# A change to a kernel

A Trainium2 kernel in raw Bass. Each change is traced through the code before it is run; then its result is given, and at the end why.

## The inputs

From the reference program:

~~~python
kernel_name = 'mk_conv_seq_d4_conv_nchw384_r2_b30434'
~~~

The reference program's inputs, by name, type and shape:

~~~text
x: float32 [2, 192, 112, 112]
L0_conv_qkv_w: float32 [192, 576]
L0_conv_proj_w: float32 [192, 192]
L0_conv_proj_b: float32 [192]
L0_conv_ln1_g: float32 [192]
L0_conv_ln1_b: float32 [192]
L0_conv_ln2_g: float32 [192]
L0_conv_ln2_b: float32 [192]
L0_conv_fc1_w: float32 [192, 768]
L0_conv_fc1_b: float32 [768]
L0_conv_fc2_w: float32 [768, 192]
L0_conv_fc2_b: float32 [192]
L1_conv_fusion_w: float32 [192, 384]
L1_conv_fusion_b: float32 [192]
L1_conv_ln_w: float32 [192]
L1_conv_ln_b: float32 [192]
L2_conv_dw_w: float32 [192, 1, 7, 7]
L2_conv_dw_b: float32 [192]
L2_conv_ln_w: float32 [192]
L2_conv_ln_b: float32 [192]
L2_conv_w1: float32 [192, 768]
L2_conv_b1: float32 [768]
L2_conv_grn_gamma: float32 [768]
L2_conv_grn_beta: float32 [768]
L2_conv_w2: float32 [768, 192]
L2_conv_b2: float32 [192]
L3_conv_w_lk: float32 [192, 1, 13, 13]
L3_conv_w_b0: float32 [192, 1, 5, 5]
L3_conv_w_b1: float32 [192, 1, 7, 7]
L3_conv_w_b2: float32 [192, 1, 7, 7]
L3_conv_w_b3: float32 [192, 1, 3, 3]
L3_conv_w_b4: float32 [192, 1, 3, 3]
L3_conv_w_b5: float32 [192, 1, 3, 3]
L3_conv_bn_gamma: float32 [7, 192]
L3_conv_bn_beta: float32 [7, 192]
L3_conv_bn_mean: float32 [7, 192]
L3_conv_bn_var: float32 [7, 192]
~~~

## The kernel

This version passes the check below. Parts that the changes do not touch are left out, as marked.

~~~python
import concourse.bass as bass
# ... lines 2 to 7 stand in the diff
C = 192
KC = 2
CH = C // KC
HID = 4 * C
MC = HID // 128
IMG, BY, BX = 2, 14, 7
HW = 112
PER = BY * BX
NB = IMG * PER
NS = IMG * BY
NH, HD = 8, 24
ROW = HW * 8
KW = 13
GP = 40
GROWS = 32
GSZ = GROWS * GP
GRUN = 24 * GP
GR0 = 9
GC0 = (9, 1)
GWRAP = 33
WRAPC = 6
# ... lines 29 to 34 stand in the diff
    def n(self):
        return self.g * self.unroll + self.j
    def upto(self, k):
# ... lines 38 to 41 left out
    def reached(self, k):
        return not self.fixed or self.n >= k
    def inside(self, count):
        return not self.fixed or 0 <= self.n < count
    def buf(self, ring):
        return self.j % ring
    def turn(self, ring):
        return self.g * (self.unroll // ring) + self.j // ring
def run_steps(eng, count, unroll, head, lag, body):
    assert (count - head) % unroll == 0
    for j in range(head):
        body(Step(0, j, unroll))
    with eng.Fori(0, (count - head) // unroll) as g:
        for j in range(unroll):
            body(Step(g, head + j, unroll))
    for j in range(count, count + lag):
        body(Step(0, j, unroll))
def at_hand(eng, value):
    return value if isinstance(value, int) else eng.snap(eng.to_reg(value))
def view(ap, dims, shift=0):
# ... lines 62 to 72 stand in the diff
        return [self.sem(f"{name}{i}") for i in range(n)]
def prepare(nc, a, d, stack):
    s = Scope(nc, "prep", stack)
    taps = ["w_lk", "w_b0", "w_b1", "w_b2", "w_b3", "w_b4", "w_b5"]
# ... lines 77 to 83 left out
    half = s.sb("half", [CH, KC, 7])
    shift = s.sb("shift", [CH, KC, 7])
    bias = s.sb("bias", [CH, KC])
    zrow = s.sb("zrow", [CH, KC, HW])
    padded = [[s.sb(f"pad{i}{h}", [CH, KC, GSZ]) for h in range(2)] for i in range(2)]
    loaded, var_ok, inv_ok, zeroed, built, biased, stored, chain, cleared = (
        s.sem(x) for x in ("loaded", "var_ok", "inv_ok", "zeroed", "built", "biased", "stored", "chain", "cleared"))
# ... lines 91 to 125 left out
            def then(ins):
                done[0] += 1
                ins.then_inc(chain, 1)
                dve.wait_ge(chain, done[0])
# ... lines 130 to 152 left out
def attention(nc, a, d, X, PS, stack):
    s = Scope(nc, "att", stack)
    XR, XB = 4, 12
# ... lines 156 to 158 left out
    gb = s.sb("gb", [CH, 2, KC])
# ... lines 160 to 163 left out
    mv = s.sb("mv", [128, 4, 2])
    ve = s.sb("ve", [128, 2])
    rs = s.sb("rs", [128, 4])
    mhalf = s.sb("mhalf", [128, 1])
# ... lines 168 to 182 left out
    psT = PS[0:CH, 7, 0:256]
# ... lines 184 to 187 left out
    wloaded, ready, loaded = s.sem("wloaded"), s.sem("ready"), s.sems("loaded", XR)
# ... lines 189 to 193 left out
    HEAD, LAG, U = 16, 9, 12
    with nc.Block() as block:
# ... lines 196 to 207 left out
            def body(t):
                if t.reached(XR):
                    sp.wait_ge(q["xn_ready"], t.n - XR + 1)
                    sp.wait_ge(q["xpb_ready"], t.n - XR + 1)
                sp.dma_start(x[:, t.buf(XR), :], d["x"][bass.ds(t.n, 1)].rearrange("o p c -> (o p) c")).then_inc(loaded[t.buf(XR)], 16)
# ... lines 213 to 228 left out
                    nc.gpsimd.tensor_scalar(ve[:, t.buf(2):t.buf(2) + 1], mv[:, t.buf(4), 1:2], 1e-5, None, ALU.add).then_inc(q["var_ok"], 1)
# ... lines 230 to 232 left out
                    nc.gpsimd.tensor_tensor(rs[:, t.buf(4):t.buf(4) + 1], ve[:, t.buf(2):t.buf(2) + 1], mhalf[:, :], ALU.pow).then_inc(q["rstd"], 1)
# ... lines 234 to 258 left out
                    nc.vector.tensor_tensor(at(X, b.n), psPJ, xpb[:, b.buf(XB), :], ALU.add).then_inc(q["resid"], 1)
# ... lines 260 to 332 left out
        def _(pe):
            pe.wait_ge(wloaded, 16 * 13)
            pe.wait_ge(ready, READY)
            def body(t):
# ... lines 337 to 411 left out
                if b.inside(NB):
                    pe.wait_ge(q["probs"], b.n + 1)
                    if b.reached(1):
                        pe.wait_ge(q["pt_ready"], b.n)
                    for hp in range(4):
                        last = nc.tensor.transpose(psPT[:, hp * 128:hp * 128 + 128], p[:, b.buf(4), hp * 128:hp * 128 + 128], ident[:, :])
# ... lines 418 to 426 stand in the diff
        self.st = s.sb("st", [128, 2, 6])
# ... lines 428 to 471 stand in the diff
        if b.reached(2):
            dve.wait_ge(q["xt"], b.n - 1)
        nc.vector.tensor_scalar(self.xn[:, b.buf(2), :], at(self.X, b.n), self.mv[:, b.buf(2), 0:1], self.rs[:, b.buf(2):b.buf(2) + 1],
                                ALU.subtract, ALU.mult).then_inc(q["xn_ready"], 1)
    def transpose(self, pe, b):
        nc, q = self.nc, self.q
        pe.wait_ge(q["xn_ready"], b.n + 1)
        if b.reached(1):
            pe.wait_ge(q["h_ready"], b.n)
# ... lines 481 to 530 stand in the diff
                    for j in range(2):
                        t = g * 2 + (j + img * BY)
                        sp.wait_ge(q["strip_ready"], t * BX + BX)
# ... lines 534 to 538 left out
        def _(pool):
            n.constants(pool)
            pool.wait_ge(q["w2loaded"], 32)
            def body(t):
# ... lines 543 to 553 stand in the diff
                    pool.wait_ge(q["w2loaded"], 32)
                    pool.wait_ge(q["x1_ready"], reached)
                    nc.gpsimd.tensor_copy(at(X, b.n), x1[:, b.buf(2), :]).then_inc(q["kept"], 1)
# ... lines 557 to 581 stand in the diff
                    if b.reached(2 * BX) and b.buf(BX) == 0:
                        act.wait_ge(stored[b.buf(2 * BX) // BX], b.turn(2 * BX) * 16)
                    for k in range(KC):
# ... lines 585 to 603 stand in the diff
                    pe.wait_ge(q["x1_ready"], b.n + 1)
                    if b.reached(1):
                        pe.wait_ge(q["strip_ready"], b.n)
                    for k in range(KC):
                        last = nc.tensor.transpose(psT1[:, k * 128:(k + 1) * 128], x1[:, b.buf(2), k * CH:(k + 1) * CH], n.ident[:, :])
                    last.then_inc(q["x1t"], 1)
                b = t.back(2)
                if b.inside(NB):
# ... lines 612 to 625 stand in the diff
    s = Scope(nc, "sobel", stack)
    wf = s.sb("wf", [CH, 2 * KC, C])
    row = s.sb("row", [128, 3, C])
# ... lines 629 to 635 left out
    mv = s.sb("mv", [128, BX, 2])
    ve = s.sb("ve", [128, BX])
    rs = s.sb("rs", [128, BX])
    mhalf = s.sb("mhalf", [128, BX])
    loaded = s.sems("loaded", KC)
    q = {x: s.sem(x) for x in ("wloaded", "ready", "dx", "sm1", "sm2", "sx1", "sx2", "sy", "fused", "f", "stats", "aggr", "var_ok",
                               "rstd", "scaled", "normed", "gelu", "added", "stored")}
    U, HEAD, LAG = 2, 2, 1
# ... lines 644 to 649 left out
    with nc.Block() as block:
# ... lines 651 to 656 left out
            def load(t, img, r):
                for k in range(KC):
                    if t.reached(1):
                        sp.wait_ge(q["sm2"], t.n * KC + k - KC + 1)
                        sp.wait_ge(q["dx"], t.n * KC + k - KC + 1)
                    sp.dma_start(xin[:, k, :, 1:HW + 1], d["x1"][img, k * CH:(k + 1) * CH, r, :]).then_inc(loaded[k], 16)
# ... lines 663 to 698 left out
                    nc.gpsimd.tensor_scalar(ve[:, :], mv[:, :, 1], 1e-5, None, ALU.add).then_inc(q["var_ok"], 1)
                    pool.wait_ge(q["var_ok"], b.n + 1)
                    nc.gpsimd.tensor_tensor(rs[:, :], ve[:, :], mhalf[:, :], ALU.pow).then_inc(q["rstd"], 1)
# ... lines 702 to 746 left out
                        nc.vector.scalar_tensor_tensor(f[:, j, :], f[:, j, :], mv[:, j, 0:1], row[:, 1, :], ALU.subtract, ALU.mult).then_inc(q["scaled"], 1)
# ... lines 748 to 753 left out
        def _(act):
            def body(t):
                act.wait_ge(q["normed"], t.n * BX + BX)
                nc.scalar.activation(f[:, :, :], f[:, :, :], ACT.Gelu).then_inc(q["gelu"], 1)
            run_steps(act, NS, U, HEAD, 0, body)
        @block.tensor
        def _(pe):
            pe.wait_ge(q["wloaded"], 64)
            def body(t):
                pe.wait_ge(q["sx2"], t.n * KC + KC)
                pe.wait_ge(q["sy"], t.n * KC + KC)
                if t.reached(2):
                    pe.wait_ge(q["f"], t.n * BX - BX)
                for j in range(BX):
                    for e in range(2 * KC):
# ... lines 769 to 775 stand in the diff
    mats = s.sb("mats", [128, R, 2, 24, 16])
    xc = s.sb("xc", [128, R, IMG, BY, BX])
# ... lines 778 to 786 stand in the diff
        return view(raw[:, b.buf(U), 0:1], [[-GP, 24], [-1, 16]], 23 * GP + 15 + 16 * shifted)
    with nc.Block() as block:
        @block.sync
# ... lines 790 to 817 stand in the diff
                        last.then_inc(q["xs_half"], 1)
                last.then_inc(q["xs_ready"], 1)
            run_steps(pool, C, U, HEAD, 0, body)
# ... lines 821 to 858 stand in the diff
                    act.wait_ge(stored[j], 16 * (C // U // 2))
# ... lines 860 to 866 stand in the diff
                pe.wait_ge(q["mats_b"], b.n + 1)
                if b.reached(4):
                    pe.wait_ge(q["result"], b.n - 3)
                src = (xc[:, b.buf(R)], xs[:, b.buf(R)].rearrange("p (i y) x -> p i y x", i=IMG))
                for i, (oy, sh) in enumerate(((0, 0), (0, 1), (-1, 0), (-1, 1), (1, 0), (1, 1))):
                    ylo, yhi = max(0, -oy), BY - max(0, oy)
                    m = mats[:, b.buf(R), sh, 8 * (1 - oy):8 * (1 - oy) + 8, :].rearrange("p r c -> p (r c)")
# ... lines 874 to 895 stand in the diff
        @block.gpsimd
        def _(pool):
            n.constants(pool)
# ... lines 899 to 951 stand in the diff
    ones = s.sb("ones", [128, 128])
    phalf = s.sb("phalf", [128, IMG, MC])
    tot = s.sb("tot", [128, IMG, MC])
    gx = s.sb("gx", [128, IMG, MC])
    mean = s.sb("mean", [128, IMG])
# ... lines 957 to 963 stand in the diff
            sp.dma_start(w2[:, :, :], a["L2_conv_w2"].rearrange("(m p) n -> p m n", m=MC)).then_inc(g["loaded"], 16)
            sp.dma_start(gbv[:, 0, :], a["L2_conv_grn_gamma"].rearrange("(m p) -> p m", m=MC)).then_inc(g["loaded"], 16)
            sp.dma_start(gbv[:, 1, :], a["L2_conv_grn_beta"].rearrange("(m p) -> p m", m=MC)).then_inc(g["loaded"], 16)
            sp.dma_start(b2[:, :], a["L2_conv_b2"].partition_broadcast(128)).then_inc(g["loaded"], 16)
        @block.gpsimd
        def _(pool):
            nc.gpsimd.memset(ones[:, :], 1.0).then_inc(g["ready"], 1)
            nc.gpsimd.memset(phalf[:, :, :], 0.5).then_inc(g["ready"], 1)
            pool.wait_ge(g["ready"], 2)
            pool.wait_ge(g["tot"], 1)
            nc.gpsimd.tensor_tensor(gx[:, :, :], tot[:, :, :], phalf[:, :, :], ALU.pow).then_inc(g["gx"], 1)
        @block.tensor
        def _(pe):
            pe.wait_ge(g["gx"], 1)
            nc.tensor.matmul(psM, ones[:, :], gx[:, :, :].rearrange("p i m -> p (i m)"), start=True, stop=True).then_inc(g["sums"], 1)
            pe.wait_ge(g["loaded"], 64)
            pe.wait_ge(g["beta"], 1)
            for m in range(MC):
                last = nc.tensor.matmul(psC, beta[:, m, :], w2[:, m, :], start=(m == 0), stop=(m == MC - 1))
            last.then_inc(g["const"], 1)
        @block.vector
        def _(dve):
            done = [0]
            def then(ins):
                done[0] += 1
                ins.then_inc(g["chain"], 1)
                dve.wait_ge(g["chain"], done[0])
            nc.vector.reduce_sum(tot[:, :, :], ss[:, :, :].rearrange("p (i n) m -> p i m n", i=IMG), AX.X).then_inc(g["tot"], 1)
            dve.wait_ge(g["loaded"], 64)
            nc.vector.tensor_copy(beta[:, :, :], view(gbv[:, 1, 0:1], [[1, MC], [0, 128]])).then_inc(g["beta"], 1)
            dve.wait_ge(g["sums"], 1)
            then(nc.vector.reduce_sum(mean[:, :], psM.rearrange("p (i m) -> p i m", i=IMG), AX.X))
            then(nc.vector.tensor_scalar(mean[:, :], mean[:, :], 1.0 / HID, 1e-6, ALU.mult, ALU.add))
            then(nc.vector.reciprocal(mean[:, :], mean[:, :]))
            for i in range(IMG):
# ... lines 999 to 1051 stand in the diff
    d["x2"] = nc.dram_tensor("scratch_x2", [NB, 128, C], F32, kind="Internal").ap()
    d["hid"] = nc.dram_tensor("scratch_hid", [NB, 128, MC, 128], F32, kind="Internal").ap()
    d["taps"] = nc.dram_tensor("scratch_taps", [2, 2, C, GSZ], F32, kind="Internal").ap()
    d["bias"] = nc.dram_tensor("scratch_bias", [C], F32, kind="Internal").ap()
    with ExitStack() as stack:
        stack.enter_context(nc.allow_non_contiguous_dma(reason="vectors of 192 to 768 elements, once"))
        prepare(nc, a, d, stack)
    with ExitStack() as whole:
        whole.enter_context(nc.allow_non_contiguous_dma(reason="vectors of 192 to 768 elements, once"))
        X = whole.enter_context(nc.sbuf_tensor("X", [128, NB, C], F32))
        PS = whole.enter_context(nc.psum_tensor("PS", [128, 8, 512], F32))
        with ExitStack() as stack:
            attention(nc, a, d, X, PS, stack)
        with ExitStack() as stack:
# ... lines 1066 to 1082 stand in the diff
    from concourse.bass_utils import run_bass_kernel_spmd
    nc = bacc.Bacc("TRN2", target_bir_lowering=False, num_devices=1)
    arrays, a = {}, {}
# ... lines 1086 to 1101 left out
~~~

## The check

Each version is built for the chip and then run in the instruction-level simulator with its race detector on. The run must end, and the outputs must be finite and agree with the reference within bounds. A version can fail by a data race, a semaphore race, a deadlock, NaN or inf, wrong values, a read of memory that it has not written, or a refusal by the build. The simulator fills memory that was never written with NaN and refuses most reads of bytes that still belong to an earlier tile.

## Change 1, to the kernel above

~~~diff
--- before.py
+++ after.py
@@ -2,6 +2,7 @@
 from concourse import mybir
 from contextlib import ExitStack
 F32 = mybir.dt.float32
+F32R = mybir.dt.float32r
 ALU = mybir.AluOpType
 ACT = mybir.ActivationFunctionType
 AX = mybir.AxisListType
@@ -29,6 +30,8 @@
 class Step:
     def __init__(self, g, j, unroll):
         self.g, self.j, self.unroll = g, j, unroll
+    def ahead(self, k):
+        return Step(self.g, self.j + k, self.unroll)
     def back(self, lag):
         return Step(self.g, self.j - lag, self.unroll)
     @property
@@ -62,11 +65,22 @@
     return bass.AP(ap.tensor, ap.offset + shift, [list(ap.ap[0])] + [list(d) for d in dims])
 def at(ap, i):
     return ap[:, bass.ds(i, 1)].rearrange("p o c -> p (o c)")
+def as_f32(ap):
+    return ap.bitcast(F32)
+def product(nc, out, lhs, rhs, chunks):
+    for c in range(chunks):
+        (lh, ll), (rh, rl) = lhs(c), rhs(c)
+        nc.tensor.matmul(out, lh, rh, start=(c == 0), stop=False)
+        nc.tensor.matmul(out, lh, rl, start=False, stop=False)
+        last = nc.tensor.matmul(out, ll, rh, start=False, stop=(c == chunks - 1))
+    return last
 class Scope:
     def __init__(self, nc, tag, stack):
         self.nc, self.tag, self.stack = nc, tag, stack
-    def sb(self, name, shape):
-        return self.stack.enter_context(self.nc.sbuf_tensor(f"{self.tag}_{name}", shape, F32))
+    def sb(self, name, shape, dtype=F32):
+        return self.stack.enter_context(self.nc.sbuf_tensor(f"{self.tag}_{name}", shape, dtype))
+    def parts(self, name, shape):
+        return self.sb(name + "_hi", shape, F32R), self.sb(name + "_lo", shape, F32R)
     def sem(self, name):
         return self.nc.alloc_semaphore(f"{self.tag}_{name}")
     def sems(self, name, n):
@@ -418,9 +432,9 @@
                     last.then_inc(q["pt"], 1)
             run_steps(pe, NB, U, HEAD, LAG, body)
 class NormUp:
-    def __init__(self, nc, s, X, PS, eps, hring):
-        self.nc, self.X, self.eps, self.hring = nc, X, eps, hring
-        self.w1 = s.sb("w1", [CH, KC, HID])
+    def __init__(self, nc, s, X, PS, eps):
+        self.nc, self.X, self.eps = nc, X, eps
+        self.w1 = s.parts("w1", [CH, KC, HID])
         self.b1 = s.sb("b1", [128, MC])
         self.gb = s.sb("gb", [CH, 2, KC])
         self.ident = s.sb("ident", [128, 128])
@@ -428,44 +442,62 @@
         self.mv = s.sb("mv", [128, 2, 2])
         self.ve = s.sb("ve", [128, 2])
         self.rs = s.sb("rs", [128, 2])
-        self.mhalf = s.sb("mhalf", [128, 1])
+        self.small = s.sb("small", [128, 2])
         self.xn = s.sb("xn", [128, 2, C])
-        self.h = s.sb("h", [CH, 2, KC, 128])
-        self.hid = s.sb("hid", [128, hring, MC, 128])
+        self.h = s.parts("h", [CH, 2, KC, 128])
         self.psU = [PS[:, 2 * i:2 * i + 2, :].rearrange("p b n -> p (b n)") for i in range(2)]
         self.psT = PS[0:CH, 4, 0:256]
-        self.q = {x: s.sem(x) for x in ("ready", "loaded", "stats", "aggr", "var_ok", "rstd", "xn_ready", "xt", "h_ready", "up", "hid_ready")}
-    def load(self, eng, w, b, g, shift):
-        for dst, src in ((self.w1[:, :, :], w.rearrange("(k p) n -> p k n", k=KC)), (self.b1[:, :], b.rearrange("(m p) -> p m", m=MC)),
+        self.psB = PS[:, 5, 0:MC]
+        self.q = {x: s.sem(x) for x in ("ready", "loaded", "w1_ready", "shift", "scaled", "high", "stats", "aggr", "var_ok", "rstd",
+                                        "xn_ready", "xt", "h_high", "h_ready", "up")}
+    def load(self, eng, raw, w, b, g, shift):
+        for dst, src in ((raw, w.rearrange("(k p) n -> p k n", k=KC)), (self.b1[:, :], b.rearrange("(m p) -> p m", m=MC)),
                          (self.gb[:, 0, :], g.rearrange("(k p) -> p k", k=KC)), (self.gb[:, 1, :], shift.rearrange("(k p) -> p k", k=KC))):
             eng.dma_start(dst, src).then_inc(self.q["loaded"], 16)
     def constants(self, pool):
-        self.nc.gpsimd.memset(self.mhalf[:, :], -0.5).then_inc(self.q["ready"], 1)
+        self.nc.gpsimd.memset(self.small[:, 0:1], self.eps).then_inc(self.q["ready"], 1)
+        self.nc.gpsimd.memset(self.small[:, 1:2], -0.5).then_inc(self.q["ready"], 1)
         self.nc.gpsimd.memset(self.ident[:, :], 0.0).then_inc(self.q["ready"], 1)
-        pool.wait_ge(self.q["ready"], 2)
+        pool.wait_ge(self.q["ready"], 3)
         self.nc.gpsimd.affine_select(out=self.ident[:, :], in_=self.ident[:, :], compare_op=ALU.not_equal, fill=1.0, base=0,
                                      pattern=[[-1, 128]], channel_multiplier=1).then_inc(self.q["ready"], 1)
-    def wait_weights(self, eng):
-        eng.wait_ge(self.q["loaded"], 16 * 4)
-        eng.wait_ge(self.q["ready"], 3)
+        pool.wait_ge(self.q["ready"], 4)
+    def shift_bias(self, pe, raw):
+        pe.wait_ge(self.q["loaded"], 16 * 4)
+        for m in range(MC):
+            for k in range(KC):
+                last = self.nc.tensor.matmul(self.psB[:, m:m + 1], raw[:, k, m * 128:(m + 1) * 128], self.gb[:, 1, k:k + 1],
+                                             start=(k == 0), stop=(k == KC - 1))
+        last.then_inc(self.q["shift"], 1)
+        pe.wait_ge(self.q["ready"], 4)
+        pe.wait_ge(self.q["w1_ready"], 2)
+    def weights(self, dve, raw):
+        nc, q = self.nc, self.q
+        dve.wait_ge(q["shift"], 1)
+        nc.vector.tensor_tensor(self.b1[:, :], self.b1[:, :], self.psB, ALU.add).then_inc(q["w1_ready"], 1)
+        for k in range(KC):
+            nc.vector.tensor_scalar(raw[:, k, :], raw[:, k, :], self.gb[:, 0, k:k + 1], None, ALU.mult).then_inc(q["scaled"], 1)
+        dve.wait_ge(q["scaled"], KC)
+        nc.vector.tensor_copy(self.w1[0][:, :, :], raw).then_inc(q["high"], 1)
+        dve.wait_ge(q["high"], 1)
+        nc.vector.tensor_tensor(self.w1[1][:, :, :], raw, as_f32(self.w1[0][:, :, :]), ALU.subtract).then_inc(q["w1_ready"], 1)
+        dve.wait_ge(q["ready"], 4)
     def stats(self, dve, b):
         nc, q = self.nc, self.q
         nc.vector.bn_stats(out=self.st[:, b.buf(2), :], in_=at(self.X, b.n)).then_inc(q["stats"], 1)
         reached = at_hand(dve, b.n + 1)
-        dve.wait_ge(q["ready"], 3)
+        dve.wait_ge(q["ready"], 4)
         dve.wait_ge(q["stats"], reached)
         nc.vector.bn_aggr(out=self.mv[:, b.buf(2), :], in_=self.st[:, b.buf(2), :]).then_inc(q["aggr"], 1)
     def rstd(self, pool, b):
         nc, q = self.nc, self.q
         one = slice(b.buf(2), b.buf(2) + 1)
-        reached = at_hand(pool, b.n + 1)
-        pool.wait_ge(q["ready"], 3)
-        pool.wait_ge(q["aggr"], reached)
-        nc.gpsimd.tensor_scalar(self.ve[:, one], self.mv[:, b.buf(2), 1:2], self.eps, None, ALU.add).then_inc(q["var_ok"], 1)
+        pool.wait_ge(q["aggr"], b.n + 1)
+        nc.gpsimd.tensor_tensor(self.ve[:, one], self.mv[:, b.buf(2), 1:2], self.small[:, 0:1], ALU.add).then_inc(q["var_ok"], 1)
         pool.wait_ge(q["var_ok"], b.n + 1)
         if b.reached(2):
             pool.wait_ge(q["xn_ready"], b.n - 1)
-        nc.gpsimd.tensor_tensor(self.rs[:, one], self.ve[:, one], self.mhalf[:, :], ALU.pow).then_inc(q["rstd"], 1)
+        nc.gpsimd.tensor_tensor(self.rs[:, one], self.ve[:, one], self.small[:, 1:2], ALU.pow).then_inc(q["rstd"], 1)
     def normalize(self, dve, b):
         nc, q = self.nc, self.q
         dve.wait_ge(q["rstd"], b.n + 1)
@@ -481,50 +513,49 @@
         for k in range(KC):
             last = nc.tensor.transpose(self.psT[:, k * 128:(k + 1) * 128], self.xn[:, b.buf(2), k * CH:(k + 1) * CH], self.ident[:, :])
         last.then_inc(q["xt"], 1)
-    def gain(self, act, b):
+    def high(self, act, b):
         nc, q = self.nc, self.q
         act.wait_ge(q["xt"], b.n + 1)
         if b.reached(2):
             act.wait_ge(q["up"], b.n - 1)
-        for k in range(KC):
-            last = nc.scalar.activation(self.h[:, b.buf(2), k, :], self.psT[:, k * 128:(k + 1) * 128], ACT.Identity,
-                                        bias=self.gb[:, 1, k:k + 1], scale=self.gb[:, 0, k:k + 1])
-        last.then_inc(q["h_ready"], 1)
+        nc.scalar.activation(self.h[0][:, b.buf(2), :, :].rearrange("p k n -> p (k n)"), self.psT, ACT.Identity).then_inc(q["h_high"], 1)
+    def low(self, dve, b):
+        nc, q = self.nc, self.q
+        dve.wait_ge(q["h_high"], b.n + 1)
+        nc.vector.tensor_tensor(self.h[1][:, b.buf(2), :, :].rearrange("p k n -> p (k n)"), self.psT,
+                                as_f32(self.h[0][:, b.buf(2), :, :]).rearrange("p k n -> p (k n)"), ALU.subtract).then_inc(q["h_ready"], 1)
     def up(self, pe, b):
         nc, q = self.nc, self.q
         pe.wait_ge(q["h_ready"], b.n + 1)
-        if b.reached(2):
-            pe.wait_ge(q["hid_ready"], b.n - 1)
         for m in range(MC):
-            for k in range(KC):
-                last = nc.tensor.matmul(self.psU[b.buf(2)][:, m * 128:(m + 1) * 128], self.w1[:, k, m * 128:(m + 1) * 128],
-                                        self.h[:, b.buf(2), k, :], start=(k == 0), stop=(k == KC - 1))
+            last = product(nc, self.psU[b.buf(2)][:, m * 128:(m + 1) * 128],
+                           lambda k: [w[:, k, m * 128:(m + 1) * 128] for w in self.w1],
+                           lambda k: [h[:, b.buf(2), k, :] for h in self.h], KC)
         last.then_inc(q["up"], 1)
-    def gelu(self, act, b, dims, dst_dims):
-        nc, q = self.nc, self.q
-        act.wait_ge(q["up"], b.n + 1)
-        for m in range(MC):
-            last = nc.scalar.activation(view(self.hid[:, b.buf(self.hring), m, 0:1], dst_dims), view(self.psU[b.buf(2)][:, m * 128:m * 128 + 1], dims),
-                                        ACT.Gelu, bias=self.b1[:, m:m + 1])
-        last.then_inc(q["hid_ready"], 1)
 def mlp(nc, a, d, X, PS, stack):
     s = Scope(nc, "mlp", stack)
-    n = NormUp(nc, s, X, PS, 1e-5, 2)
-    w2 = s.sb("w2", [128, MC, C])
+    n = NormUp(nc, s, X, PS, 1e-5)
+    w2 = s.parts("w2", [128, MC, C])
     b2 = s.sb("b2", [128, C])
-    ab = s.sb("ab", [128, 2, C])
     x1 = s.sb("x1", [128, 2, C])
-    strip = s.sb("strip", [CH, 2, KC, 8, HW])
+    strips = s.sb("strips", [128, 2 * KC * ROW])
+    strip = strips[0:CH, :].rearrange("p (t k r x) -> p t k r x", t=2, k=KC, r=8)
+    w1raw = strips[0:CH, 0:KC * HID].rearrange("p (k n) -> p k n", k=KC)
+    w2raw = strips[:, KC * HID:KC * HID + MC * C].rearrange("p (m n) -> p m n", m=MC)
+    raw = s.sb("raw", [128, MC, 128])
+    hid = s.parts("hid", [128, 2, MC, 128])
     psD = [PS[:, 6 + i, 0:C] for i in range(2)]
     psT1 = PS[0:CH, 5, 0:256]
-    q = {x: s.sem(x) for x in ("w2loaded", "ab_ready", "down", "x1_ready", "kept", "x1t", "strip_ready")}
+    q = {x: s.sem(x) for x in ("w2loaded", "w2high", "w2_ready", "gelu", "hid_high", "hid_ready", "biased", "down", "x1_ready", "kept", "x1t",
+                               "strip_ready")}
     stored = s.sems("stored", 2)
     U, HEAD, LAG = 14, 14, 6
+    H = MC // 2
     with nc.Block() as block:
         @block.sync
         def _(sp):
-            n.load(sp, a["L0_conv_fc1_w"], a["L0_conv_fc1_b"], a["L0_conv_ln2_g"], a["L0_conv_ln2_b"])
-            sp.dma_start(w2[:, :, :], a["L0_conv_fc2_w"].rearrange("(m p) n -> p m n", m=MC)).then_inc(q["w2loaded"], 16)
+            n.load(sp, w1raw, a["L0_conv_fc1_w"], a["L0_conv_fc1_b"], a["L0_conv_ln2_g"], a["L0_conv_ln2_b"])
+            sp.dma_start(w2raw, a["L0_conv_fc2_w"].rearrange("(m p) n -> p m n", m=MC)).then_inc(q["w2loaded"], 16)
             sp.dma_start(b2[:, :], a["L0_conv_fc2_b"].partition_broadcast(128)).then_inc(q["w2loaded"], 16)
             for img in range(IMG):
                 with sp.Fori(0, BY // 2) as g:
@@ -543,11 +574,10 @@
                 b = t
                 if b.inside(NB):
                     n.rstd(pool, b)
-                b = t.back(4)
-                if b.inside(NB):
-                    if b.reached(2):
-                        pool.wait_ge(q["x1_ready"], b.n - 1)
-                    nc.gpsimd.tensor_tensor(ab[:, b.buf(2), :], at(X, b.n), b2[:, :], ALU.add).then_inc(q["ab_ready"], 1)
+                b = t.back(2)
+                if b.inside(NB):
+                    pool.wait_ge(n.q["xn_ready"], b.n + 1)
+                    nc.gpsimd.tensor_tensor(at(X, b.n), at(X, b.n), b2[:, :], ALU.add).then_inc(q["biased"], 1)
                 b = t.back(6)
                 if b.inside(NB):
                     reached = at_hand(pool, b.n + 1)
@@ -557,25 +587,50 @@
             run_steps(pool, NB, U, HEAD, LAG, body)
         @block.vector
         def _(dve):
-            def body(t):
+            n.weights(dve, w1raw)
+            dve.wait_ge(q["w2loaded"], 32)
+            nc.vector.tensor_copy(w2[0][:, :, :], w2raw).then_inc(q["w2high"], 1)
+            dve.wait_ge(q["w2high"], 1)
+            nc.vector.tensor_tensor(w2[1][:, :, :], w2raw, as_f32(w2[0][:, :, :]), ALU.subtract).then_inc(q["w2_ready"], 1)
+            def body(t):
+                b = t.back(4)
+                if b.inside(NB):
+                    for e in range(2):
+                        half = slice(e * H, e * H + H)
+                        dve.wait_ge(q["gelu"], b.n * 2 + e + 1)
+                        if b.reached(2):
+                            dve.wait_ge(q["down"], b.n - 1)
+                        nc.vector.tensor_copy(hid[0][:, b.buf(2), half, :], raw[:, half, :]).then_inc(q["hid_high"], 1)
+                    for e in range(2):
+                        half = slice(e * H, e * H + H)
+                        dve.wait_ge(q["hid_high"], b.n * 2 + e + 1)
+                        nc.vector.tensor_tensor(hid[1][:, b.buf(2), half, :], raw[:, half, :], as_f32(hid[0][:, b.buf(2), half, :]),
+                                                ALU.subtract).then_inc(q["hid_ready"], 1)
+                b = t.back(2)
+                if b.inside(NB):
+                    n.low(dve, b)
+                b = t.back(5)
+                if b.inside(NB):
+                    dve.wait_ge(q["down"], b.n + 1)
+                    dve.wait_ge(q["biased"], b.n + 1)
+                    if b.reached(2):
+                        dve.wait_ge(q["x1t"], b.n - 1)
+                        dve.wait_ge(q["kept"], b.n - 1)
+                    nc.vector.tensor_tensor(x1[:, b.buf(2), :], psD[b.buf(2)], at(X, b.n), ALU.add).then_inc(q["x1_ready"], 1)
                 b = t.back(1)
                 if b.inside(NB):
                     n.normalize(dve, b)
                 if t.inside(NB):
                     n.stats(dve, t)
-                b = t.back(5)
-                if b.inside(NB):
-                    dve.wait_ge(q["down"], b.n + 1)
-                    dve.wait_ge(q["ab_ready"], b.n + 1)
-                    if b.reached(2):
-                        dve.wait_ge(q["x1t"], b.n - 1)
-                        dve.wait_ge(q["kept"], b.n - 1)
-                    nc.vector.tensor_tensor(x1[:, b.buf(2), :], psD[b.buf(2)], ab[:, b.buf(2), :], ALU.add).then_inc(q["x1_ready"], 1)
             run_steps(dve, NB, U, HEAD, LAG, body)
         @block.scalar
         def _(act):
-            n.wait_weights(act)
-            def body(t):
+            act.wait_ge(n.q["w1_ready"], 2)
+            act.wait_ge(q["w2_ready"], 1)
+            def body(t):
+                b = t.back(2)
+                if b.inside(NB):
+                    n.high(act, b)
                 b = t.back(6)
                 if b.inside(NB):
                     act.wait_ge(q["x1t"], b.n + 1)
@@ -585,19 +640,20 @@
                         dst = strip[:, b.buf(2 * BX) // BX, k, :, b.buf(BX) * 16:b.buf(BX) * 16 + 16].rearrange("p r (w c) -> p w r c", w=2)
                         last = nc.scalar.activation(dst, psT1[:, k * 128:(k + 1) * 128].rearrange("p (w r c) -> p w r c", w=2, r=8), ACT.Identity)
                     last.then_inc(q["strip_ready"], 1)
-                b = t.back(2)
-                if b.inside(NB):
-                    n.gain(act, b)
                 b = t.back(3)
                 if b.inside(NB):
-                    if b.reached(2):
-                        act.wait_ge(q["down"], b.n - 1)
-                    n.gelu(act, b, [[1, 128]], [[1, 128]])
+                    act.wait_ge(n.q["up"], b.n + 1)
+                    for m in range(MC):
+                        if m % H == 0 and b.reached(1):
+                            act.wait_ge(q["hid_ready"], b.n * 2 - 1 + m // H)
+                        last = nc.scalar.activation(raw[:, m, :], n.psU[b.buf(2)][:, m * 128:(m + 1) * 128], ACT.Gelu, bias=n.b1[:, m:m + 1])
+                        if m % H == H - 1:
+                            last.then_inc(q["gelu"], 1)
             run_steps(act, NB, U, HEAD, LAG, body)
         @block.tensor
         def _(pe):
-            n.wait_weights(pe)
-            pe.wait_ge(q["w2loaded"], 32)
+            n.shift_bias(pe, w1raw)
+            pe.wait_ge(q["w2_ready"], 1)
             def body(t):
                 b = t.back(6)
                 if b.inside(NB):
@@ -612,14 +668,15 @@
                     n.transpose(pe, b)
                 b = t.back(5)
                 if b.inside(NB):
-                    pe.wait_ge(n.q["hid_ready"], b.n + 1)
+                    pe.wait_ge(q["hid_ready"], b.n * 2 + 2)
                     if b.reached(2):
                         pe.wait_ge(q["x1_ready"], b.n - 1)
-                    for m in range(MC):
-                        last = nc.tensor.matmul(psD[b.buf(2)], n.hid[:, b.buf(2), m, :], w2[:, m, :], start=(m == 0), stop=(m == MC - 1))
-                    last.then_inc(q["down"], 1)
+                    product(nc, psD[b.buf(2)], lambda m: [x[:, b.buf(2), m, :] for x in hid], lambda m: [w[:, m, :] for w in w2], MC)\
+                        .then_inc(q["down"], 1)
                 b = t.back(3)
                 if b.inside(NB):
+                    if b.reached(2):
+                        pe.wait_ge(q["gelu"], b.n * 2 - 2)
                     n.up(pe, b)
             run_steps(pe, NB, U, HEAD, LAG, body)
 def sobel(nc, a, d, X, PS, stack):
@@ -769,7 +826,7 @@
                         last = nc.tensor.matmul(psF(t, j), edge[:, e, j, :], wf[:, e, :], start=(e == 0), stop=(e == 2 * KC - 1))
                     last.then_inc(q["fused"], 1)
             run_steps(pe, NS, U, HEAD, 0, body)
-def depthwise(nc, tag, taps, bias, X, PS, out, stack):
+def depthwise(nc, tag, turn, q, loaded, taps, bias, X, PS, out, stack):
     s = Scope(nc, tag, stack)
     U, HEAD, LAG, R = 4, 8, 2, 2
     raw = s.sb("raw", [128, U, GRUN])
@@ -778,9 +835,8 @@
     xs = s.sb("xs", [128, R, IMG * BY, BX])
     brow = s.sb("brow", [128, C])
     res = s.sb("res", [128, 2, U, NB]) if out is not None else None
-    loaded = s.sems("loaded", U)
-    q = {x: s.sem(x) for x in ("bloaded", "ready", "mats_a", "mats_b", "xc_ready", "xs_half", "xs_ready", "conv", "result")}
-    stored = s.sems("stored", 2)
+    first = turn * C
+    stored = s.sems("stored", 2) if out is not None else None
     def ps(b):
         return PS[:, b.buf(4), 0:NB].rearrange("p (i y x) -> p i y x", i=IMG, y=BY)
     def toeplitz(b, shifted):
@@ -790,28 +846,28 @@
         def _(sp):
             sp.dma_start(brow[:, :], bias.partition_broadcast(128)).then_inc(q["bloaded"], 16)
             def body(t):
-                b = t
+                b = t.ahead(first)
                 if b.reached(U):
                     sp.wait_ge(q["mats_a"], b.n - U + 1)
                     sp.wait_ge(q["mats_b"], b.n - U + 1)
                 for h in range(2):
-                    src = bass.AP(taps.tensor, taps.offset + h * C * GSZ + b.n * GSZ, [[GP, 8], [1, 8], [1, GRUN]])
+                    src = bass.AP(taps.tensor, taps.offset + h * C * GSZ + t.n * GSZ, [[GP, 8], [1, 8], [1, GRUN]])
                     sp.dma_start(raw[64 * h:64 * h + 64, b.buf(U), :], src).then_inc(loaded[b.buf(U)], 16)
             run_steps(sp, C, U, HEAD, 0, body)
         @block.gpsimd
         def _(pool):
             nc.gpsimd.memset(xs[:, :, :, :], 0.0).then_inc(q["ready"], 1)
-            pool.wait_ge(q["ready"], 1)
-            def body(t):
-                b = t
+            pool.wait_ge(q["ready"], turn + 1)
+            def body(t):
+                b = t.ahead(first)
                 reached = at_hand(pool, b.n - R + 1)
-                pool.wait_ge(q["ready"], 1)
+                pool.wait_ge(q["ready"], turn + 1)
                 if b.reached(R):
                     pool.wait_ge(q["conv"], reached)
                 for h in range(2):
                     if h:
                         pool.wait_ge(q["xs_half"], b.n + 1)
-                    src = X[64 * h:64 * h + 64, :, bass.ds(b.n, 1)].rearrange("p (y x) o -> p y (x o)", x=BX)
+                    src = X[64 * h:64 * h + 64, :, bass.ds(t.n, 1)].rearrange("p (y x) o -> p y (x o)", x=BX)
                     dst = xs[64 * h:64 * h + 64, b.buf(R), :, :]
                     last = nc.gpsimd.tensor_copy(dst[:, :, h:h + BX - 1], src[:, :, 1 - h:BX - h])
                     if not h:
@@ -821,38 +877,39 @@
         @block.vector
         def _(dve):
             def body(t):
-                b = t
+                b = t.ahead(first)
                 if b.reached(R):
                     dve.wait_ge(q["conv"], b.n - R + 1)
-                nc.vector.tensor_copy(xc[:, b.buf(R)].rearrange("p i y x -> p (i y x)"), X[:, :, bass.ds(b.n, 1)].rearrange("p b o -> p (b o)"))\
+                nc.vector.tensor_copy(xc[:, b.buf(R)].rearrange("p i y x -> p (i y x)"), X[:, :, bass.ds(t.n, 1)].rearrange("p b o -> p (b o)"))\
                     .then_inc(q["xc_ready"], 1)
                 dve.wait_ge(loaded[b.buf(U)], b.turn(U) * 32 + 32)
                 nc.vector.tensor_copy(mats[:, b.buf(R), 0], toeplitz(b, 0)).then_inc(q["mats_a"], 1)
             run_steps(dve, C, U, HEAD, 0, body)
         @block.scalar
         def _(act):
-            act.wait_ge(q["bloaded"], 16)
-            def body(t):
-                b = t
-                if b.inside(C):
+            act.wait_ge(q["bloaded"], 16 * (turn + 1))
+            def body(t):
+                if t.inside(C):
+                    b = t.ahead(first)
                     if b.reached(R):
                         act.wait_ge(q["conv"], b.n - R + 1)
                     act.wait_ge(loaded[b.buf(U)], b.turn(U) * 32 + 32)
                     nc.scalar.activation(mats[:, b.buf(R), 1], toeplitz(b, 1), ACT.Identity).then_inc(q["mats_b"], 1)
-                b = t.back(2)
-                if b.inside(C):
+                c = t.back(2)
+                if c.inside(C):
+                    b = c.ahead(first)
                     act.wait_ge(q["conv"], b.n + 1)
                     src = PS[:, b.buf(4), 0:NB]
                     if out is None:
-                        dst = X[:, :, bass.ds(b.n, 1)].rearrange("p b o -> p (b o)")
+                        dst = X[:, :, bass.ds(c.n, 1)].rearrange("p b o -> p (b o)")
                     else:
-                        dst = res[:, b.buf(2 * U) // U, b.buf(U), :]
-                        if b.reached(2 * U) and b.buf(U) == 0:
-                            act.wait_ge(stored[b.buf(2 * U) // U], b.turn(2 * U) * 16)
-                    nc.scalar.activation(dst, src, ACT.Identity, bias=brow[:, bass.ds(b.n, 1)]).then_inc(q["result"], 1)
-                    if out is not None and b.buf(U) == U - 1:
+                        dst = res[:, c.buf(2 * U) // U, c.buf(U), :]
+                        if c.reached(2 * U) and c.buf(U) == 0:
+                            act.wait_ge(stored[c.buf(2 * U) // U], c.turn(2 * U) * 16)
+                    nc.scalar.activation(dst, src, ACT.Identity, bias=brow[:, bass.ds(c.n, 1)]).then_inc(q["result"], 1)
+                    if out is not None and c.buf(U) == U - 1:
                         act.wait_ge(q["result"], b.n + 1)
-                        act.dma_start(out[bass.ds(b.n - (U - 1), U)].rearrange("c p b -> p c b"), res[:, b.buf(2 * U) // U]).then_inc(stored[b.buf(2 * U) // U], 16)
+                        act.dma_start(out[bass.ds(c.n - (U - 1), U)].rearrange("c p b -> p c b"), res[:, c.buf(2 * U) // U]).then_inc(stored[c.buf(2 * U) // U], 16)
             run_steps(act, C, 2 * U, HEAD, LAG, body)
             if out is not None:
                 for j in range(2):
@@ -860,7 +917,7 @@
         @block.tensor
         def _(pe):
             def body(t):
-                b = t
+                b = t.ahead(first)
                 pe.wait_ge(q["xc_ready"], b.n + 1)
                 pe.wait_ge(q["xs_ready"], b.n + 1)
                 pe.wait_ge(q["mats_a"], b.n + 1)
@@ -874,22 +931,24 @@
                     last = nc.tensor.matmul(ps(b)[:, :, ylo:yhi, :], m, src[sh][:, :, ylo + oy:yhi + oy, :], start=(i == 0), stop=(i == 5))
                 last.then_inc(q["conv"], 1)
             run_steps(pe, C, U, HEAD, 0, body)
-def hidden(nc, a, d, X, PS, gain2, cvec, stack):
+def hidden(nc, a, d, X, PS, ss, stack):
     s = Scope(nc, "hid", stack)
     HR = 4
-    n = NormUp(nc, s, X, PS, 1e-6, HR)
+    n = NormUp(nc, s, X, PS, 1e-6)
+    hid = s.sb("hid", [128, HR, MC, 128])
+    w1raw = hid[0:CH, 0:2, :, :].rearrange("p r m n -> p (r m n)").rearrange("p (k n) -> p k n", k=KC)
     sq = s.sb("sq", [128, 2, MC, 128])
-    ss = s.sb("ss", [128, NB, MC])
-    q = {x: s.sem(x) for x in ("sq", "ss")}
+    q = {x: s.sem(x) for x in ("hid_ready", "sq", "sqv", "ss")}
     stored = s.sems("stored", HR)
     U, HEAD, LAG = 4, 8, 4
+    PM = 3
     with nc.Block() as block:
         @block.sync
         def _(sp):
-            n.load(sp, a["L2_conv_w1"], a["L2_conv_b1"], a["L2_conv_ln_w"], a["L2_conv_ln_b"])
+            n.load(sp, w1raw, a["L2_conv_w1"], a["L2_conv_b1"], a["L2_conv_ln_w"], a["L2_conv_ln_b"])
             def body(b):
-                sp.wait_ge(n.q["hid_ready"], b.n + 1)
-                sp.dma_start(d["hid"][bass.ds(b.n, 1)].rearrange("o p m t -> (o p) m t"), n.hid[:, b.buf(HR), :, :]).then_inc(stored[b.buf(HR)], 16)
+                sp.wait_ge(q["hid_ready"], b.n + 1)
+                sp.dma_start(d["hid"][bass.ds(b.n, 1)].rearrange("o p m t -> (o p) m t"), hid[:, b.buf(HR), :, :]).then_inc(stored[b.buf(HR)], 16)
             run_steps(sp, NB, U, HEAD, 0, body)
             for j in range(HR):
                 sp.wait_ge(stored[j], 16 * (NB // HR))
@@ -899,53 +958,71 @@
             def body(t):
                 if t.inside(NB):
                     n.rstd(pool, t)
-                b = t.back(3)
-                if b.inside(NB):
-                    pool.wait_ge(n.q["hid_ready"], b.n + 1)
+                b = t.back(4)
+                if b.inside(NB):
+                    pool.wait_ge(q["hid_ready"], b.n + 1)
                     if b.reached(2):
                         pool.wait_ge(q["ss"], b.n - 1)
-                    hb = n.hid[:, b.buf(HR), :, :]
-                    nc.gpsimd.tensor_tensor(sq[:, b.buf(2)], hb, hb, ALU.mult).then_inc(q["sq"], 1)
+                    hb = hid[:, b.buf(HR), 0:PM, :]
+                    nc.gpsimd.tensor_tensor(sq[:, b.buf(2), 0:PM], hb, hb, ALU.mult).then_inc(q["sq"], 1)
             run_steps(pool, NB, U, HEAD, LAG, body)
         @block.vector
         def _(dve):
+            n.weights(dve, w1raw)
             def body(t):
                 b = t.back(1)
                 if b.inside(NB):
                     n.normalize(dve, b)
+                b = t.back(2)
+                if b.inside(NB):
+                    n.low(dve, b)
+                b = t.back(4)
+                if b.inside(NB):
+                    dve.wait_ge(q["hid_ready"], b.n + 1)
+                    hb = hid[:, b.buf(HR), PM:MC, :]
+                    nc.vector.tensor_tensor(sq[:, b.buf(2), PM:MC], hb, hb, ALU.mult).then_inc(q["sqv"], 1)
+                    dve.wait_ge(q["sqv"], b.n + 1)
+                    dve.wait_ge(q["sq"], b.n + 1)
+                    nc.vector.reduce_sum(at(ss, b.n), sq[:, b.buf(2)], AX.X).then_inc(q["ss"], 1)
                 if t.inside(NB):
                     n.stats(dve, t)
-                b = t.back(4)
-                if b.inside(NB):
-                    dve.wait_ge(q["sq"], b.n + 1)
-                    nc.vector.reduce_sum(at(ss, b.n), sq[:, b.buf(2)], AX.X).then_inc(q["ss"], 1)
             run_steps(dve, NB, U, HEAD, LAG, body)
         @block.scalar
         def _(act):
-            n.wait_weights(act)
+            act.wait_ge(n.q["w1_ready"], 2)
             def body(t):
                 b = t.back(2)
                 if b.inside(NB):
-                    n.gain(act, b)
+                    n.high(act, b)
                 b = t.back(3)
                 if b.inside(NB):
+                    act.wait_ge(n.q["up"], b.n + 1)
                     if b.reached(HR):
                         act.wait_ge(stored[b.buf(HR)], b.turn(HR) * 16)
-                        act.wait_ge(q["sq"], b.n - HR + 1)
-                    n.gelu(act, b, [[16, 8], [8, 2], [1, 8]], [[8, 8], [64, 2], [1, 8]])
+                        act.wait_ge(q["ss"], b.n - HR + 1)
+                    for m in range(MC):
+                        last = nc.scalar.activation(hid[:, b.buf(HR), m, :].rearrange("p (w r c) -> p r w c", w=2, r=8),
+                                                    n.psU[b.buf(2)][:, m * 128:(m + 1) * 128].rearrange("p (r w c) -> p r w c", w=2, r=8),
+                                                    ACT.Gelu, bias=n.b1[:, m:m + 1])
+                    last.then_inc(q["hid_ready"], 1)
             run_steps(act, NB, U, HEAD, LAG, body)
         @block.tensor
         def _(pe):
-            n.wait_weights(pe)
+            n.shift_bias(pe, w1raw)
             def body(t):
                 b = t.back(2)
                 if b.inside(NB):
                     n.transpose(pe, b)
                 b = t.back(3)
                 if b.inside(NB):
+                    if b.reached(2):
+                        pe.wait_ge(q["hid_ready"], b.n - 1)
                     n.up(pe, b)
             run_steps(pe, NB, U, HEAD, LAG, body)
+def response_norm(nc, a, PS, ss, gain2, cvec, stack):
+    s = Scope(nc, "grn", stack)
     w2 = s.sb("w2", [128, MC, C])
+    w2s = s.sb("w2s", [128, IMG, MC, C])
     gbv = s.sb("gbv", [128, 2, MC])
     beta = s.sb("beta", [128, MC, 128])
     b2 = s.sb("b2", [128, C])
@@ -957,7 +1034,7 @@
     scale = s.sb("scale", [128, IMG, MC])
     psM = PS[:, 0, 0:IMG * MC]
     psC = PS[:, 1, 0:C]
-    g = {x: s.sem("grn_" + x) for x in ("loaded", "ready", "tot", "gx", "sums", "chain", "beta", "const")}
+    g = {x: s.sem(x) for x in ("loaded", "ready", "tot", "gx", "sums", "chain", "beta", "const")}
     with nc.Block() as block:
         @block.sync
         def _(sp):
@@ -999,53 +1076,69 @@
                 then(nc.vector.scalar_tensor_tensor(scale[:, i, :], gx[:, i, :], mean[:, i:i + 1], gbv[:, 0, :], ALU.mult, ALU.mult))
             then(nc.vector.tensor_scalar(scale[:, :, :], scale[:, :, :], 1.0, None, ALU.add))
             for i in range(IMG):
-                for m in range(MC):
-                    nc.vector.tensor_scalar(gain2[:, i, m, :], w2[:, m, :], scale[:, i, m:m + 1], None, ALU.mult)
+                then(nc.vector.tensor_tensor(w2s[:, i], w2[:, :, :], view(scale[:, i, 0:1], [[1, MC], [0, C]]), ALU.mult))
+            then(nc.vector.tensor_copy(gain2[0][:, :, :, :], w2s[:, :, :, :]))
+            then(nc.vector.tensor_tensor(gain2[1][:, :, :, :], w2s[:, :, :, :], as_f32(gain2[0][:, :, :, :]), ALU.subtract))
             dve.wait_ge(g["const"], 1)
             nc.vector.tensor_tensor(cvec[:, :], psC, b2[:, :], ALU.add)
 def project(nc, a, d, X, PS, gain2, cvec, stack):
     s = Scope(nc, "down", stack)
     R = BX
-    hid = s.sb("hid", [128, R, MC, 128])
+    raw = s.sb("raw", [128, R, MC, 128])
+    hid = s.parts("hid", [128, 2, MC, 128])
     x2 = s.sb("x2", [128, R, C])
-    hloaded, xloaded = s.sems("hloaded", R), s.sems("xloaded", R)
-    q = {x: s.sem(x) for x in ("resid", "down", "out")}
+    loaded = s.sems("loaded", R)
+    q = {x: s.sem(x) for x in ("resid", "hid_high", "hid_ready", "down", "out")}
+    U = 2 * R
     with nc.Block() as block:
         @block.sync
         def _(sp):
             def body(b):
                 if b.reached(R):
-                    sp.wait_ge(q["down"], b.n - R + 1)
-                sp.dma_start(hid[:, b.buf(R)], d["hid"][bass.ds(b.n, 1)].rearrange("o p m t -> (o p) m t")).then_inc(hloaded[b.buf(R)], 16)
+                    sp.wait_ge(q["hid_ready"], b.n - R + 1)
+                sp.dma_start(raw[:, b.buf(R)], d["hid"][bass.ds(b.n, 1)].rearrange("o p m t -> (o p) m t")).then_inc(loaded[b.buf(R)], 16)
                 if b.reached(R):
                     sp.wait_ge(q["out"], b.n - R + 1)
-                sp.dma_start(x2[:, b.buf(R), :], d["x2"][bass.ds(b.n, 1)].rearrange("o p c -> (o p) c")).then_inc(xloaded[b.buf(R)], 16)
+                sp.dma_start(x2[:, b.buf(R), :], d["x2"][bass.ds(b.n, 1)].rearrange("o p c -> (o p) c")).then_inc(loaded[b.buf(R)], 16)
             run_steps(sp, NB, R, R, 0, body)
         @block.gpsimd
         def _(pool):
             def body(b):
-                pool.wait_ge(xloaded[b.buf(R)], b.turn(R) * 16 + 16)
+                pool.wait_ge(loaded[b.buf(R)], b.turn(R) * 32 + 32)
                 nc.gpsimd.tensor_tensor(x2[:, b.buf(R), :], x2[:, b.buf(R), :], cvec[:, :], ALU.add).then_inc(q["resid"], 1)
             run_steps(pool, NB, R, R, 0, body)
+        @block.scalar
+        def _(act):
+            def body(b):
+                act.wait_ge(loaded[b.buf(R)], b.turn(R) * 32 + 32)
+                if b.reached(2):
+                    act.wait_ge(q["down"], b.n - 1)
+                nc.scalar.activation(hid[0][:, b.buf(2)], raw[:, b.buf(R)], ACT.Identity).then_inc(q["hid_high"], 1)
+            run_steps(act, NB, U, U, 0, body)
         @block.vector
         def _(dve):
-            def body(b):
-                dve.wait_ge(q["resid"], b.n + 1)
-                dve.wait_ge(q["down"], b.n + 1)
-                nc.vector.tensor_tensor(at(X, b.n), PS[:, b.buf(R), 0:C], x2[:, b.buf(R), :], ALU.add).then_inc(q["out"], 1)
-            run_steps(dve, NB, R, R, 0, body)
+            def body(t):
+                b = t
+                if b.inside(NB):
+                    dve.wait_ge(q["hid_high"], b.n + 1)
+                    nc.vector.tensor_tensor(hid[1][:, b.buf(2)], raw[:, b.buf(R)], as_f32(hid[0][:, b.buf(2)]), ALU.subtract).then_inc(q["hid_ready"], 1)
+                b = t.back(1)
+                if b.inside(NB):
+                    dve.wait_ge(q["resid"], b.n + 1)
+                    dve.wait_ge(q["down"], b.n + 1)
+                    nc.vector.tensor_tensor(at(X, b.n), PS[:, b.buf(R), 0:C], x2[:, b.buf(R), :], ALU.add).then_inc(q["out"], 1)
+            run_steps(dve, NB, U, U, 1, body)
         @block.tensor
         def _(pe):
             for img in range(IMG):
                 def body(b):
-                    b = Step(b.g, b.j + img * PER, R)
-                    pe.wait_ge(hloaded[b.buf(R)], b.turn(R) * 16 + 16)
+                    b = Step(b.g, b.j + img * PER, U)
+                    pe.wait_ge(q["hid_ready"], b.n + 1)
                     if b.reached(R):
                         pe.wait_ge(q["out"], b.n - R + 1)
-                    for m in range(MC):
-                        last = nc.tensor.matmul(PS[:, b.buf(R), 0:C], hid[:, b.buf(R), m, :], gain2[:, img, m, :], start=(m == 0), stop=(m == MC - 1))
-                    last.then_inc(q["down"], 1)
-                run_steps(pe, PER, R, R, 0, body)
+                    product(nc, PS[:, b.buf(R), 0:C], lambda m: [x[:, b.buf(2), m, :] for x in hid], lambda m: [w[:, img, m, :] for w in gain2], MC)\
+                        .then_inc(q["down"], 1)
+                run_steps(pe, PER, U, U, 0, body)
 def build(nc, a, out):
     d = {"x": a["x"]}
     d["x1"] = nc.dram_tensor("scratch_x1", [IMG, C, HW + 2, HW], F32, kind="Internal").ap()
@@ -1066,17 +1159,23 @@
             mlp(nc, a, d, X, PS, stack)
         with ExitStack() as stack:
             sobel(nc, a, d, X, PS, stack)
+        sems = Scope(nc, "dw", whole)
+        convs = ({x: sems.sem(x) for x in ("bloaded", "ready", "mats_a", "mats_b", "xc_ready", "xs_half", "xs_ready", "conv", "result")},
+                 sems.sems("loaded", 4))
         with ExitStack() as stack:
-            depthwise(nc, "dw7", d["taps"][0], a["L2_conv_dw_b"], X, PS, None, stack)
+            depthwise(nc, "dw7", 0, *convs, d["taps"][0], a["L2_conv_dw_b"], X, PS, None, stack)
         with ExitStack() as both:
-            gain2 = both.enter_context(nc.sbuf_tensor("gain2", [128, IMG, MC, C], F32))
+            gain2 = [both.enter_context(nc.sbuf_tensor(f"gain2_{p}", [128, IMG, MC, C], F32R)) for p in ("hi", "lo")]
             cvec = both.enter_context(nc.sbuf_tensor("cvec", [128, C], F32))
-            with ExitStack() as stack:
-                hidden(nc, a, d, X, PS, gain2, cvec, stack)
+            with nc.sbuf_tensor("ss", [128, NB, MC], F32) as ss:
+                with ExitStack() as stack:
+                    hidden(nc, a, d, X, PS, ss, stack)
+                with ExitStack() as stack:
+                    response_norm(nc, a, PS, ss, gain2, cvec, stack)
             with ExitStack() as stack:
                 project(nc, a, d, X, PS, gain2, cvec, stack)
         with ExitStack() as stack:
-            depthwise(nc, "dw13", d["taps"][1], d["bias"], X, PS, out, stack)
+            depthwise(nc, "dw13", 1, *convs, d["taps"][1], d["bias"], X, PS, out, stack)
 def kernel(**inputs):
     import numpy as np
     import concourse.bacc as bacc
~~~

### Trace

1. The hunks in order.
   - Helpers: `F32R`, `ahead`, `as_f32`, `product` and `parts`.
   - `NormUp`: `w1` and `h` become hi/lo pairs, the gain folds into the weights, the shift folds into `b1` through `psB` (bank 5), and new semaphores come in.
   - `mlp`: raw weights lie inside `strips`, `raw` and split `hid` are new, `b2` is added into `X`, and the bodies are reordered.
   - `depthwise`: shared semaphores with an offset `first = turn * C`.
   - `hidden`: `w1raw` lies in `hid`, squares are split Pool/Vector, and the bodies are reordered.
   - `response_norm`: split off, with `w2s` and hi/lo `gain2`.
   - `project`: `raw` ring 7, hi/lo `hid` ring 2, and a scalar stage.
   - `build`: new allocation and calls.

2. Weight preparation. Who writes raw, and is it read before scaling?
   - `shift_bias` waits `loaded` 64, then issues 12 matmuls into bank 5.
   - `last.then_inc(q["shift"], 1)` releases Vector. Matmuls complete in program order, so all reads of `raw` are done.
   - Vector adds `psB` to `b1` (`w1_ready` 1), scales, waits `scaled` 2, copies high, waits `high` 1, then subtracts (`w1_ready` 2).
   - PE waits `w1_ready` 2 before reusing bank 5 as `psT1`. Each start in bank 5 comes after the previous column's group ended.
   - Scalar waits `w1_ready` 2 and `w2_ready` 1 before it writes `strip`. The overlay closes.

3. Overlay sizes. `w1raw` needs 2*768 = 1536 floats and `w2raw` needs 1152, together 2688 of 3584. In `hidden`, `hid[0:CH, 0:2]` has 2*6*128 = 1536 floats, an exact fit.

4. Space in `hidden`, in bytes.
   - `X` 150528, `gain2` 2*9216 = 18432, `cvec` 768, `ss` 4704: 174432.
   - `w1` 12288, `h` 4096, `hid` 12288, `sq` 6144, `xn` 1536, `ident` 512: 36864. The small tensors, rounded up, add about 256.
   - Total 211552, against about 208 KiB. It fits by about 1,200.
   - `mlp`: 150528 + 12288 + 768 + 1536 + 4096 + 9216 + 768 + 1536 + 14336 + 3072 + 12288 = 210432, which fits.
   - `project`: 169728 + 21504 + 12288 + 5376 = 208896, which fits.

5. `mlp` rings. `raw` has one slot. Scalar for b waits `hid_ready` at 2b-1 before half 0 and at 2b before half 1. Vector increments it once per half, after its last read of that half. At b=1 the values are 1 and 2, which match. `up` waits `gelu` 2b-2, which is 2 at b=2: both halves of block 0, so `psU` slot 0 is free. `hid` waits `down` b-1. All close.

6. `mlp` and `X`. Pool adds `b2` in place after `xn_ready` b+1, and both of Vector's statistics reads precede that normalise. Vector waits `biased` b+1 before reading, and Pool's `kept` copy waits `x1_ready` b+1. This closes.

7. `mlp` cycles, at body t.
   - Vector waits for `gelu` of t-4 (Scalar body t-1), `h_high` of t-2 (Scalar body t, first item), `down` of t-5 (PE body t), `biased` of t-5 (Pool body t-3), `kept` of t-7 (Pool body t-1), and `rstd` of t-1 (Pool body t-1).
   - PE body t needs `x1_ready` of t-6 and `hid_ready` of t-5. The first is Vector body t-1 and so is the second.
   - Pool body t-1 needs `aggr` of t-1, from Vector body t-1. No cycle appears.

8. `depthwise`, turn 0. `first` is 0, so counts stay as before. For turn 1, `b.n` starts at 192. `loaded` has had 48 uses of 32 per slot, and `b.turn(4)` starts at 48, giving 48*32+32. The `res` ring uses `c`, whose `stored` semaphores are fresh. This agrees.

9. `hidden`, Vector's body order: `normalize` of t-1, `low` of t-2, then for b = t-4 the squares with `dve.wait_ge(q["sq"], b.n + 1)` and the `reduce_sum`, and only then `if t.inside(NB): n.stats(dve, t)`. Pool's body order: `n.rstd(pool, t)`, whose first line is `pool.wait_ge(q["aggr"], b.n + 1)`, then for b = t-4 the multiply that increments `sq`. Can each engine be behind the other?

10. Bodies 0 to 3 by hand.
    - Vector: `stats(0)` to `stats(3)` give `aggr` = 4. The t-4 part is outside, because n is negative and g is the integer 0 in the head of 8.
    - Pool: `rstd(0)` to `rstd(3)` wait for 1 to 4 and pass. The t-4 part is outside, so `sq` = 0.

11. Body 4.
    - Vector: `normalize(3)` needs `rstd` 4, which is there. `low(2)` needs `h_high` 3: PE transposes block 2 after `h_ready` 2 and Scalar copies it, so it passes. For b = 0, `hid_ready` 1 arrives from Scalar body 3, and `sqv` reaches 1. Then Vector waits `sq` >= 1.
    - Pool: `rstd(4)` waits `aggr` >= 5. The fifth increment is the `bn_aggr` in Vector's `stats(4)`, which comes after Vector's wait on `sq`. The first increment of `sq` comes after `rstd(4)` on Pool.
    - Vector waits for Pool and Pool waits for Vector. Does any other line increment `sq` or `aggr`? `sq` has only Pool's multiply, and `aggr` only `stats`. The removed order had Pool squaring at back(3) and Vector running `stats` before the `sq` wait, so neither side was behind the other. Nothing breaks the cycle now.

12. Remaining places.
    - Vector's write of `sq[PM:MC]` over the slot read two trips before: the `sqv` wait of the preceding trip concerns an instruction issued after that read, and Vector's queue is strict FIFO by the Trainium skill's PSUM page.
    - `response_norm` chains each dependent Vector step through `then`.
    - `project` counts 32 per `loaded` turn. The next `raw` load waits `hid_ready`, which follows Scalar's wait for the full 32, so no early increment can stand in.
    - `project`'s PE step for image 1 has j+98, and 98 is a multiple of 14, so slots agree.

13. Operands. Each new Vector subtraction from PSUM has one PSUM input, no Pool instruction touches PSUM, and matmul outputs stay within a bank. Nothing printed shows a build refusal over types.

14. Weighing. The overlays, rings and space close. The wait cycle in `hidden` at body 4 is met on every schedule, since it depends only on the queues' orders. The forecast is a deadlock in `hidden`, between Vector's wait on `sq` 1 and Pool's wait on `aggr` 5.

Verdict before the run: it deadlocks (chance of passing: 3 in 100).

### Result

The version deadlocked.

~~~text
DeadlockException: Deadlock detected!
simulate(): machine quiescent with 8 timeline(s) still parked — deadlock:
  Core 0: DVE waits for PL, PL waits for DVE.
  The program has branches, so an instruction said to be still to come may never run.
  Core 0: DVE is stuck at I-9842 (TensorReduce, kernel.py:986): hid_sq (Sem219) is 0 and must be >= 1. PL I-9698 (TensorTensor, kernel.py:967) would add 1, but comes 3 instructions after I-9693, where PL is stuck; 11 more instructions would add to it.
  Core 0: PL is stuck at I-9693 (TensorTensor, kernel.py:496): hid_aggr (Sem210) is 4 and must be >= 5. DVE I-9846 (BNStatsAggregate, kernel.py:491) would add 1, but comes 3 instructions after I-9842, where DVE is stuck; 7 more instructions would add to it.
  Core 0: ACT is stuck at I-10096 (EventSemaphore, just before kernel.py:521): hid_xt (Sem214) is 4 and must be >= 5. PE I-10380 (Matmult, kernel.py:514) would add 1, but comes 2 instructions after I-10378, where PE is stuck; 7 more instructions would add to it.
  Core 0: SP is stuck at I-9608 (DMACopy, kernel.py:951): hid_hid_ready (Sem218) is 3 and must be >= 4. ACT I-10104 (Activation, kernel.py:1004) would add 1, but comes 7 instructions after I-10096, where ACT is stuck; 8 more instructions would add to it.
  Core 0: PE is stuck at I-10378 (EventSemaphore, just before kernel.py:514): hid_xn_ready (Sem213) is 4 and must be >= 5. DVE I-9849 (TensorScalarPtr, kernel.py:506) would add 1, but comes 5 instructions after I-9842, where DVE is stuck; 7 more i
~~~

## Trying a fix

Step 11 found it: DVE's TensorReduce waits for hid_sq at 1 with 0 present, and PL waits for hid_aggr at 5 with 4 present. The aggregate must precede the hid_sq wait in DVE's queue. Moving n.stats restores that order and keeps the split squares.

~~~diff
--- before.py
+++ after.py
@@ -977,4 +977,6 @@
                 if b.inside(NB):
                     n.low(dve, b)
+                if t.inside(NB):
+                    n.stats(dve, t)
                 b = t.back(4)
                 if b.inside(NB):
@@ -985,6 +987,4 @@
                     dve.wait_ge(q["sq"], b.n + 1)
                     nc.vector.reduce_sum(at(ss, b.n), sq[:, b.buf(2)], AX.X).then_inc(q["ss"], 1)
-                if t.inside(NB):
-                    n.stats(dve, t)
             run_steps(dve, NB, U, HEAD, LAG, body)
         @block.scalar
~~~

At body 4 Vector now raises aggr to 5 before it waits for sq, so Pool finishes rstd(4) and multiplies for block 0. Vector's stats(t) still follows normalize(t-1), so the mv slots keep their guards, and no count or space total changes. The remaining risk lies in stages this run never reached: response_norm, project, the second depthwise call, and the final comparison with the hi/lo products. Their counts agree on a recount. Chance of passing: 88 in 100.

The patched version passed the check.

The pass confirms that moving `n.stats` cures the cycle; the patched version was not run on a chip. "The aggregate must precede the hid_sq wait in DVE's queue" is too strong: running Pool's multiply before `n.rstd` would also break the cycle. The patch takes back only the change's placing of `n.stats` after the `sq` wait, and adds no wait. Pool's order stays as the change left it.

## Why change 1 failed

The rule comes from the code: each engine meets its waits in program order, so two awaited increments must not each lie behind their own engine's wait for the other. Before the change, `n.stats(dve, t)` ran ahead of Vector's `sq` wait. A chip would hang too (not run): the Trainium skill's page on debugging hangs names an unsatisfiable set of semaphore waits as a cause.

The trace in hindsight. The forecast was right, and for the real cause. Steps 9 to 11 decided it.

Step 6 is false at "both of Vector's statistics reads": only `bn_stats` reads `X`, while `bn_aggr` reads `self.st`, so there is one such read before the normalise. Its conclusion stands. Step 9 calls the `aggr` wait the first line of `rstd`; two assignments stand before it, and it is the first wait, which changes nothing.

The first run stopped in `hidden`, so it said nothing of `response_norm`, `project` or the second `depthwise`; the patched version passed through all three. Each version is built before it is simulated, so the first run, which ended in the simulator, already shows that the build accepts the allocations of step 4 and the float32r operands that step 13 left open. The trace named no second fault, and the pass shows none.

To carry over. When work is reordered or its lag changed inside bodies on two engines that wait on each other, write both orders side by side and run the first body where the lagged part becomes active. Check that the two awaited increments do not both sit behind their own engine's wait on the other; one alone may, as Pool's `sq` increment still does in the patched version.
